# A change to a kernel

A Trainium2 kernel in raw Bass. Each change is traced through the code before it is run; then its result is given, and at the end why.

## The inputs

The reference program's inputs, by name, type and shape:

~~~text
x: float32 [64, 256, 256]
ctx_1024: float32 [64, 77, 256]
L0_attn_Wq: float32 [256, 128]
L0_attn_bq: float32 [128]
L0_attn_Wk: float32 [256, 128]
L0_attn_bk: float32 [128]
L0_attn_Wv: float32 [256, 128]
L0_attn_bv: float32 [128]
L0_attn_Wa: float32 [256, 1]
L0_attn_ba: float32 [1]
L0_attn_Wb: float32 [256, 1]
L0_attn_bb: float32 [1]
L0_attn_Wg: float32 [256, 128]
L0_attn_bg: float32 [128]
L0_attn_Wo: float32 [128, 256]
L0_attn_bo: float32 [256]
L0_ffn_clip_x: float32 [1]
L0_ffn_clip_down: float32 [1]
L0_ffn_w_gate: float32 [704, 256]
L0_ffn_w_up: float32 [704, 256]
L0_ffn_w_down: float32 [256, 704]
L1_attn_Wq: float32 [16, 16, 256]
L1_attn_bq: float32 [16, 16]
L1_attn_Wk: float32 [16, 16, 256]
L1_attn_bk: float32 [16, 16]
L1_attn_Wv: float32 [16, 16, 256]
L1_attn_bv: float32 [16, 16]
L1_attn_Wp: float32 [256, 256]
L1_attn_bp: float32 [256]
L1_xattn_Wq: float32 [256, 256]
L1_xattn_Wk: float32 [256, 256]
L1_xattn_Wv: float32 [256, 256]
L1_xattn_Wp: float32 [256, 256]
L1_xattn_focusing_factor: float32 []
L1_ffn_w_freq_real: float32 [256, 256]
L1_ffn_w_freq_imag: float32 [256, 256]
L1_ffn_bias: float32 [256]
~~~

## The kernel

This version passes the check below. Parts that the changes do not touch are left out, as marked.

~~~python
from contextlib import ExitStack
import concourse.bass as bass
from concourse import mybir
F32 = mybir.dt.float32
BF16 = mybir.dt.bfloat16
I32 = mybir.dt.int32
ALU = mybir.AluOpType
ACT = mybir.ActivationFunctionType
AX_X = mybir.AxisListType.X
RMAX = bass.bass_isa.ReduceOp.max
B = 64
T = 256
D = 256
C = 128
V = 77
I = 704
H = 16
HD = D // H
P = 128
NT = T // P
ND = D // P
NI = -(-I // P)
LASTI = I - (NI - 1) * P
PAIRS = B // 2
LEVELS = 6
KEEP = max(int(0.7 * HD), 1)
QMAX = 127.0
LN_EPS = 1e-5
EPS = 1e-6
MAGIC = 12582912.0
# ... lines 31 to 50 left out
        bq = sb("bq", [P, 1])
# ... lines 52 to 57 left out
        before = sb("before", [P, 3 * P])
# ... lines 59 to 65 left out
        xn = each("xn", [P, NT, D])
        xT = each("xT", [P, ND, T])
        cT = each("cT", [P, ND, V])
        stats = each("stats", [P, NT, 6])
        mv = each("mv", [P, NT, 2])
        rstd = each("rstd", [P, NT])
# ... lines 72 to 99 left out
        oT = each("oT", [C, T])
# ... lines 101 to 110 left out
        bank = [[ctx.enter_context(nc.psum_tensor(f"a_b{p}{k}", [P, 512], F32)) for k in range(2)]
                for p in range(CHAINS)]
# ... lines 113 to 115 left out
        s_x = [sem(f"x_in{p}") for p in range(CHAINS)]
        s_cx = [sem(f"ctx_in{p}") for p in range(CHAINS)]
        s_st = sem("stats")
        s_mv = sem("meanvar")
        s_ve = sem("vareps")
        s_rs = sem("rstd")
        s_xn = sem("xn")
        s_xbo = sem("xbo")
        s_tr = sem("xn_transposed")
        s_xT = sem("xT")
        s_cT = sem("cT")
        s_ctr = sem("ctx_transposed")
        s_pr = sem("projected")
# ... lines 129 to 168 left out
        s_P = sem("P")
# ... lines 170 to 173 left out
        s_sc = sem("scores")
        s_mx = sem("rowmax")
# ... lines 176 to 183 left out
        s_out = [sem(f"stored{p}") for p in range(CHAINS)]
# ... lines 185 to 277 left out
            def rsqrt(p, n):
                pool.wait_ge(s_mv, count(i, p, 2, n, 3))
                if n:
                    pool.wait_ge(s_xn, count(i, p, 2, n - 1, 3))
                pool.tensor_tensor(rstd[p][:, :], mv[p][:, :, 1], lneps[:, :], ALU.add).then_inc(s_ve, 1)
                pool.wait_ge(s_ve, count(i, p, 1, n, 3))
                pool.tensor_tensor(rstd[p][:, :], rstd[p][:, :], half[:, :], ALU.pow).then_inc(s_rs, 1)
# ... lines 285 to 381 left out
            def normed(dst, src, p, n):
                for t in range(NT):
                    dve.wait_ge(s_rs, count(i, p, 1, n, 3))
                    dve.tensor_scalar(dst[:, t, :], src[:, t, :], mv[p][:, t, 0:1], rstd[p][:, t:t + 1],
                                      ALU.subtract, ALU.mult).then_inc(s_xn, 1)
            def stat(src, p, n):
                for t in range(NT):
                    dve.bn_stats(stats[p][:, t, :], src[:, t, :]).then_inc(s_st, 1)
                dve.wait_ge(s_st, count(i, p, 2, n, 3))
                dve.memset(idle[p][:, :], 0.0)
                for t in range(NT):
                    dve.bn_aggr(mv[p][:, t, :], stats[p][:, t, :]).then_inc(s_mv, 1)
# ... lines 394 to 502 left out
            def turn(p, dst, src):
                for k in range(ND):
                    for t in range(NT):
                        last = pe.transpose(dst[:, k * T + t * P:k * T + (t + 1) * P],
                                            src[:, t, k * P:(k + 1) * P], ident[:, :])
                return last
# ... lines 509 to 653 left out
        down = sb("down", [P, ND, I])
# ... lines 655 to 657 left out
        bank = [ctx.enter_context(nc.psum_tensor(f"w_b{k}", [P, 512], F32)) for k in range(8)]
# ... lines 659 to 661 left out
        s_pe = sem("turned")
# ... lines 663 to 738 left out
        def turn(name, out, scale=1.0):
            def go(pe, b):
                for k in range(ND):
                    for o in range(ND):
                        last = pe.transpose(b[:, k * D + o * P:k * D + (o + 1) * P],
                                            square[name][:, o, k * P:(k + 1) * P], K.ident[:, :])
                return last
            jobs.append((go, lambda act, b: act.activation(out, b[:, :], ACT.Copy, scale=scale)))
# ... lines 747 to 807 left out
def phase_gate_up(nc, K, xn3, hs):
    with ExitStack() as ctx:
        def sb(name, shape, dt=F32):
            return ctx.enter_context(nc.sbuf_tensor("b_" + name, shape, dt))
        def sb2(name, shape, dt=F32):
            return [sb(f"{name}{p}", shape, dt) for p in range(2)]
        def sem(name):
            return ctx.enter_context(nc.semaphore("b_" + name))
        def sem2(name):
            return [sem(f"{name}{p}") for p in range(2)]
        BANKS = 3
        x = sb2("x", [P, NT, D])
        xq = sb2("xq", [P, NT, D])
        xT = sb2("xT", [P, ND, T], BF16)
# ... lines 822 to 836 left out
        s_x = sem2("x_in")
        s_q1 = sem2("clipped")
        s_q2 = sem2("rounded")
        s_tr = sem2("turned")
        s_xT = sem2("xT")
        s_gu = [sem2(f"gate_up{r}") for r in range(BANKS)]
        s_si = [sem2(f"silu{r}") for r in range(BANKS)]
        s_h = [sem2(f"h{r}") for r in range(BANKS)]
        s_pp = sem2("part")
        s_pk = sem2("peak")
        s_out = sem2("stored")
# ... lines 848 to 963 left out
def phase_self(nc, K, x2, hs, x4s):
    with ExitStack() as ctx:
        def sb(name, shape, dt=F32):
            return ctx.enter_context(nc.sbuf_tensor("c_" + name, shape, dt))
        def sb2(name, shape, dt=F32):
            return [sb(f"{name}{p}", shape, dt) for p in range(2)]
        def sem(name):
            return ctx.enter_context(nc.semaphore("c_" + name))
        def sem2(name):
            return [sem(f"{name}{p}") for p in range(2)]
        STEPS = H // 2
        NE = 4
# ... lines 976 to 978 left out
        srow = sb("srow", [P, 1, D])
        zero = sb("zero", [P, 1])
        idle = sb2("idle", [P, 1])
        h = sb2("h", [P, NI, T])
        hq = sb2("hq", [P, NI, T], BF16)
        x = sb2("x", [P, NT, D])
        x3 = sb2("x3", [P, NT, D])
        xb = sb2("xb", [P, NT, D])
        x4 = sb2("x4", [P, NT, D])
        xn = sb2("xn", [P, NT, D])
        xT = sb2("xT", [P, ND, T])
        stats = sb2("stats", [P, NT, 6])
        mv = sb2("mv", [P, NT, 2])
        rstd = sb2("rstd", [P, NT])
        qf = sb2("qf", [P, NT, D])
        Qs = sb2("Qs", [P, NT, H, P], BF16)
        Ks = sb("Ks", [P, NT, H, P], BF16)
        QS = sb2("QS", [P, H, T], BF16)
        KS = sb2("KS", [P, H, T], BF16)
        mr = sb2("mr", [P, NT, H])
        vs = sb2("vs", [P, NT, H, 32])
        E = [sb(f"E{n}", [P, 2, NT, T]) for n in range(NE)]
        MR = 6 * HD
        oT = sb2("oT", [P, 4, T])
        ro = sb2("ro", [P, NT, H])
        o = sb2("o", [P, NT, D])
        S = [ctx.enter_context(nc.psum_tensor(f"c_s{r}", [P, 1024], F32)) for r in range(2)]
        m0 = [ctx.enter_context(nc.psum_tensor(f"c_m0{p}", [P, 512], F32)) for p in range(2)]
        m1 = [ctx.enter_context(nc.psum_tensor(f"c_m1{p}", [P, 512], F32)) for p in range(2)]
# ... lines 1008 to 1010 left out
        s_h = sem2("h_in")
        s_x = sem2("x_in")
        s_h1 = sem2("h_clipped")
        s_h2 = sem2("h_rounded")
        s_hq = sem2("hq")
        s_dn = sem2("down")
        s_xs = sem2("down_scaled")
        s_x3 = sem2("x3")
        s_xb = sem2("residual_bias")
        s_bs = sem2("stats")
        s_mv = sem2("meanvar")
        s_ve = sem2("vareps")
        s_rs = sem2("rstd")
        s_xn = sem2("xn")
        s_tr = sem2("turned")
        s_xT = sem2("xT")
        s_vp = sem2("v_product")
        s_vs = sem2("v")
        s_qp = sem2("q_product")
        s_kp = sem2("k_product")
        s_qb = sem2("qk_biased")
        s_p1 = sem2("part1")
        s_r1 = sem2("rest1")
        s_p2 = sem2("part2")
        s_p3 = sem2("part3")
        s_sk = sem2("stacked")
        s_st = sem2("stack_turned")
        s_qe0 = sem2("stack_out_dve")
        s_qe1 = sem2("stack_out_act")
        s_mr = sem2("maxima_parts")
        s_s1 = [sem(f"scores_st{r}") for r in range(2)]
        s_mx = [sem(f"maxima{r}") for r in range(2)]
        s_mt = sem2("maxima_turned")
        s_qm = sem2("maxima_rows")
        s_s2 = [sem(f"scores_ts{r}") for r in range(2)]
        s_ex = [sem(f"exponentials{r}") for r in range(2)]
        s_av = [sem(f"weighted{n}") for n in range(NE)]
        s_ao = sem2("attention_out")
        s_oT = sem2("oT")
        s_ob = sem2("o_turned")
        s_ro = sem2("ro")
        s_o = sem2("o")
        s_pr = sem2("projected")
        s_x4 = sem2("x4")
        s_out = sem2("stored")
        block = ctx.enter_context(nc.Block())
        TURNS = 2
        PRE = 8
        @block.sync
        def _(sp):
            def load_h(p, b):
                sp.dma_start(h[p][:, :, :].rearrange("p j t -> p (j t)"),
                             hs[bass.ds(b, 1), :, :].rearrange("o p c -> p (o c)")).then_inc(s_h[p], 16)
            def load_x(p, b):
                sp.dma_start(x[p][:, :, :], rows(x2, b)).then_inc(s_x[p], 16)
            for p in range(2):
                load_h(p, p)
                load_x(p, p)
            with sp.Fori(0, PAIRS - 1) as i:
                for p in range(2):
                    sp.wait_ge(s_hq[p], i + 1)
                    load_h(p, 2 * i + 2 + p)
                    sp.wait_ge(s_x3[p], i + 1)
                    load_x(p, 2 * i + 2 + p)
                for p in range(2):
                    sp.wait_ge(s_x4[p], i + 1)
                    sp.dma_start(rows(x4s, 2 * i + p), x4[p][:, :, :]).then_inc(s_out[p], 16)
            for p in range(2):
                sp.wait_ge(s_x4[p], PAIRS)
# ... lines 1080 to 1085 stand in the diff
            pool.memset(half[:, :], -0.5).then_inc(s_c, 1)
            pool.memset(lneps[:, :], LN_EPS).then_inc(s_c, 1)
            for p in range(2):
                pool.memset(Qs[p][:, :, :, :], 0.0).then_inc(s_c, 1)
                pool.memset(vs[p][:, :, :, :], 0.0).then_inc(s_c, 1)
            pool.memset(Ks[:, :, :, :], 0.0).then_inc(s_c, 1)
            pool.memset(zero[:, :], 0.0).then_inc(s_c, 1)
            for p in range(2):
                pool.sem_inc(s_out[p], 16)
            pool.wait_ge(s_c, PRE)
# ... lines 1096 to 1107 stand in the diff
                pool.tensor_tensor(qh, qh, slot[0], ALU.subtract).then_inc(s_r1[p], 1)
                pool.wait_ge(s_r1[p], 2 * i + n + 1)
                pool.tensor_tensor(slot[1], qh, zero[:, :].unsqueeze(2).to_broadcast([P, NT * H, HD]),
                                   ALU.add).then_inc(s_p2[p], 1)
                pool.wait_ge(s_p2[p], 2 * i + n + 1)
# ... lines 1113 to 1175 stand in the diff
            def link(ins):
                nonlocal n
                n += 1
                ins.then_inc(s_ch, 1)
                dve.wait_ge(s_ch, n)
            dve.wait_ge(s_g, 1)
            link(dve.tensor_tensor(g[:, 1:2], g[:, 0:1], K.csig[:, 1:2], ALU.mult))
            link(dve.tensor_scalar(g[:, 1:2], g[:, 1:2], 1.0 / QMAX, None, ALU.mult))
# ... lines 1184 to 1293 stand in the diff
                for k in range(ND):
                    for t in range(NT):
                        last = pe.transpose(bank[p][:, k * T + t * P:k * T + (t + 1) * P],
                                            src[p][:, t, k * P:(k + 1) * P], K.ident[:, :])
                last.then_inc(s_tr[p], 1)
            def project(bank, p, w):
                for t in range(NT):
                    for k in range(ND):
# ... lines 1302 to 1308 stand in the diff
                    for hh in range(4):
                        for t in range(NT):
                            last = pe.transpose((m0, m1)[c % 2][p][:, :].bitcast(BF16)
# ... lines 1312 to 1416 stand in the diff
    with ExitStack() as ctx:
        def sb(name, shape, dt=F32):
            return ctx.enter_context(nc.sbuf_tensor("d_" + name, shape, dt))
        def each(name, shape, dt=F32):
            return [sb(f"{name}{p}", shape, dt) for p in range(CHAINS)]
        def sems(name):
            return [ctx.enter_context(nc.semaphore(f"d_{name}{p}")) for p in range(CHAINS)]
        KW = P + P // HD
        TURNS = 4
        SMALL = HD - KEEP
        half = sb("half", [P, NT])
        lneps = sb("lneps", [P, NT])
        idle = each("idle", [P, 1])
        x = each("x", [P, NT, D])
        x5 = each("x5", [P, NT, D])
        xb = each("xb", [P, NT, D])
        xn = each("xn", [P, NT, D])
        xT = each("xT", [P, ND, T])
        xo = each("xo", [P, NT, D])
        stats = each("stats", [P, NT, 6])
        mv = each("mv", [P, NT, 2])
        rstd = each("rstd", [P, NT])
# ... lines 1439 to 1444 left out
        kt = each("kt", [V, H, 8])
# ... lines 1446 to 1449 left out
        qt = each("qt", [P, NT * H, 8])
        qs = each("qs", [P, 4, NT])
        o = each("o", [P, NT, D])
        rz = each("rz", [P, NT, ND, P // HD])
        m0, m1 = [[ctx.enter_context(nc.psum_tensor(f"d_m{k}{p}", [P, 512], F32)) for p in range(CHAINS)]
                  for k in range(2)]
        s_c = ctx.enter_context(nc.semaphore("d_constants"))
        s_x = sems("x_in")
        s_cx = sems("ctx_in")
        s_bs = sems("stats")
        s_mv = sems("meanvar")
        s_ve = sems("vareps")
        s_rs = sems("rstd")
        s_xn = sems("xn")
        s_tr = sems("turned")
        s_xT = sems("xT")
# ... lines 1466 to 1482 left out
        s_pr = sems("projected")
        s_x5 = sems("x5")
        s_xb = sems("residual_bias")
        s_x6 = sems("result")
        s_out = sems("stored")
        block = ctx.enter_context(nc.Block())
        def y_of(p, t):
            return (m1, m0)[t][p][:, :].rearrange("p (k c) -> p k c", k=ND)
        @block.sync
        def _(sp):
            def load(p, b):
                sp.dma_start(x[p][:, :, :], rows(x4, b)).then_inc(s_x[p], 16)
# ... lines 1495 to 1497 left out
            def store(p, b):
                sp.dma_start(rows(out, b), xo[p][:, :, :]).then_inc(s_out[p], 16)
# ... lines 1500 to 1502 left out
            with sp.Fori(0, ROUNDS - 1) as i:
# ... lines 1504 to 1515 left out
            for p in range(CHAINS):
                sp.wait_ge(s_out[p], 16 * (ROUNDS + 1))
        @block.gpsimd
        def _(pool):
            pool.memset(half[:, :], -0.5).then_inc(s_c, 1)
            pool.memset(lneps[:, :], LN_EPS).then_inc(s_c, 1)
            for p in range(CHAINS):
                pool.sem_inc(s_x6[p], 1)
                pool.sem_inc(s_out[p], 16)
            pool.wait_ge(s_c, 2)
            def rsqrt(p, n):
                pool.wait_ge(s_mv[p], 4 * i + 2 * n + 2)
                if n:
                    pool.wait_ge(s_xn[p], 4 * i + 2)
                pool.tensor_tensor(rstd[p][:, :], mv[p][:, :, 1], lneps[:, :], ALU.add).then_inc(s_ve[p], 1)
                pool.wait_ge(s_ve[p], 2 * i + n + 1)
                pool.tensor_tensor(rstd[p][:, :], rstd[p][:, :], half[:, :], ALU.pow).then_inc(s_rs[p], 1)
# ... lines 1533 to 1546 left out
                def turned(p, n):
                    act.wait_ge(s_tr[p], TURNS * i + n + 1)
                    act.copy(xT[p][:, :, :], m0[p][:, :]).then_inc(s_xT[p], 1)
# ... lines 1550 to 1589 left out
            def stat(src, p, n):
                for t in range(NT):
                    dve.bn_stats(stats[p][:, t, :], src[:, t, :]).then_inc(s_bs[p], 1)
                dve.wait_ge(s_bs[p], 4 * i + 2 * n + 2)
                dve.memset(idle[p][:, :], 0.0)
                for t in range(NT):
                    dve.bn_aggr(mv[p][:, t, :], stats[p][:, t, :]).then_inc(s_mv[p], 1)
            def normed(src, p, n):
                for t in range(NT):
                    dve.wait_ge(s_rs[p], 2 * i + n + 1)
                    dve.tensor_scalar(xn[p][:, t, :], src[:, t, :], mv[p][:, t, 0:1], rstd[p][:, t:t + 1],
                                      ALU.subtract, ALU.mult).then_inc(s_xn[p], 1)
# ... lines 1602 to 1717 left out
            def turn(p, src):
                for k in range(ND):
                    for t in range(NT):
                        last = pe.transpose(m0[p][:, k * T + t * P:k * T + (t + 1) * P],
                                            src[p][:, t, k * P:(k + 1) * P], K.ident[:, :])
                last.then_inc(s_tr[p], 1)
            def project(p, w):
                for t in range(NT):
                    for k in range(ND):
                        last = pe.matmul(m1[p][:, t * D:(t + 1) * D], xT[p][:, k, t * P:(t + 1) * P],
                                         w[:, k, :], start=k == 0, stop=k == ND - 1)
                return last
# ... lines 1730 to 1789 left out
    K.hpeak = sb("hpeak", [P, 1])
    K.Wq = sb("Wq", [P, ND, D])
    K.Wk = sb("Wk", [P, ND, D])
    K.Wv = sb("Wv", [P, ND, D])
    K.Wp = sb("Wp", [P, ND, D])
    K.bq = sb("bq", [P, 1, D])
    K.bk = sb("bk", [P, 1, D])
    K.bv = sb("bv", [P, 1, D])
    K.bp = sb("bp", [P, 1, D])
    K.bf = sb("bf", [P, 1, D])
    K.Xq = sb("Xq", [P, ND, D])
    K.Xkv = sb("Xkv", [P, ND, 2 * D])
    K.Xp = sb("Xp", [P, ND, D])
    K.M = sb("M", [P, ND, D])
    K.wg = sb("wg", [P, ND, I], BF16)
    K.wu = sb("wu", [P, ND, I], BF16)
    K.wd = sb("wd", [P, NI, D], BF16)
    K.sgate = sb("sgate", [P, NI])
    K.sup = sb("sup", [P, NI])
    K.sdown = sb("sdown", [P, ND])
    K.srep = sb("srep", [P, ND, P])
    K.srow = sb("srow", [P, 1, D])
    K.clip = sb("clip", [P, 2])
    K.cexp = sb("cexp", [P, 2])
    K.csig = sb("csig", [P, 2])
    K.focus = sb("focus", [P, 1])
    K.rank = sb("rank", [P, 1, D], I32)
    K.magic = sb("magic", [P, 1])
    K.eps = sb("eps", [P, 1])
    K.one77 = sb("one77", [P, 1])
    K.heads = sb("heads", [P, P // HD, 1])
    K.blocks = sb("blocks", [P, P // HD, HD])
def build(nc, A, out):
    x2 = nc.dram_tensor("x2_scratch", (B, T, D), F32, kind="Internal").ap()
    xn3 = nc.dram_tensor("xn3_scratch", (B, T, D), F32, kind="Internal").ap()
    x4 = nc.dram_tensor("x4_scratch", (B, T, D), F32, kind="Internal").ap()
    hs = nc.dram_tensor("h_scratch", (B, P, NI * T), F32, kind="Internal").ap()
    numbers = range(min(nc.free_semaphores), max(nc.free_semaphores) + 1)
    with ExitStack() as ctx:
        def sb(name, shape, dt=F32):
            return ctx.enter_context(nc.sbuf_tensor("k_" + name, shape, dt))
        K = Kept()
        K.ident = sb("ident", [P, P])
        K.identb = sb("identb", [P, P], BF16)
        K.peak = sb("peak", [P, 1])
# ... lines 1835 to 1877 left out
~~~

## The check

Each version is built for the chip and then run in the instruction-level simulator with its race detector on. The run must end, and the outputs must be finite and agree with the reference within bounds. A version can fail by a data race, a semaphore race, a deadlock, NaN or inf, wrong values, a read of memory that it has not written, or a refusal by the build. The simulator fills memory that was never written with NaN and refuses most reads of bytes that still belong to an earlier tile. The race detector takes semaphore waits and drains, with what follows from them, as order. Queue order serves between TensorE's matmuls and transposes, except in the row-tile case below; on another engine it does not order a compute instruction's write after an earlier compute instruction's read, whatever the distance. It also counts as data races, when nothing orders them, two engines on one PSUM bank and 32-partition quadrant, reads included; two matmuls from different row tiles of one tiling mode into one bank and quadrant; and two Pool instructions in which different Q7 cores both read or both write the same 16 partitions, the cores being counted from each operand's start partition. A wait on an engine's compute instruction covers its earlier compute instructions. Most reads of SBUF or PSUM bytes last written under another tensor's name are refused, padding included.

## Change 1, to the kernel above

~~~diff
--- before.py
+++ after.py
@@ -1080,6 +1080,13 @@
                 sp.dma_start(rows(x4s, 2 * (PAIRS - 1) + p), x4[p][:, :, :]).then_inc(s_out[p], 16)
             for p in range(2):
                 sp.wait_ge(s_out[p], 16 * (PAIRS + 1))
+        def steps(engine, step):
+            step(0, 0, None, 0)
+            with engine.Fori(0, PAIRS - 1) as i:
+                step(1, i, 0, i)
+                step(0, i + 1, 1, i)
+            step(1, PAIRS - 1, 0, PAIRS - 1)
+            step(None, 0, 1, PAIRS - 1)
         @block.gpsimd
         def _(pool):
             pool.partition_all_reduce(g[:, 0:1], K.hpeak[:, :], P, RMAX).then_inc(s_g, 1)
@@ -1096,12 +1103,12 @@
             pool.memset(Ks[:, :, :, MR:MR + 3], 1.0).then_inc(s_c, 1)
             for p in range(2):
                 pool.memset(vs[p][:, :, :, HD:HD + 1], 1.0).then_inc(s_c, 1)
-            def rsqrt(p):
+            def rsqrt(p, i):
                 pool.wait_ge(s_mv[p], 2 * i + 2)
                 pool.tensor_tensor(rstd[p][:, :], mv[p][:, :, 1], lneps[:, :], ALU.add).then_inc(s_ve[p], 1)
                 pool.wait_ge(s_ve[p], i + 1)
                 pool.tensor_tensor(rstd[p][:, :], rstd[p][:, :], half[:, :], ALU.pow).then_inc(s_rs[p], 1)
-            def parts(p, stack, n, a, b, c):
+            def parts(p, i, stack, n, a, b, c):
                 qh = qf[p][:, :, :].rearrange("p t (h e) -> p (t h) e", h=H)
                 slot = [stack[:, :, :, s * HD:(s + 1) * HD].rearrange("p t h e -> p (t h) e") for s in (a, b, c)]
                 pool.wait_ge(s_p1[p], 2 * i + n + 1)
@@ -1113,63 +1120,72 @@
                 pool.tensor_tensor(slot[2], qh, slot[1], ALU.subtract).then_inc(s_p3[p], 1)
             with pool.Fori(0, PAIRS) as i:
                 for p in range(2):
-                    rsqrt(p)
-                for p in range(2):
-                    parts(p, Qs[p], 0, 0, 3, 5)
-                for p in range(2):
-                    parts(p, Ks, 1, 0, 1, 2)
-                for p in range(2):
+                    rsqrt(p, i)
+                    parts(p, i, Qs[p], 0, 0, 3, 5)
+                    parts(p, i, Ks, 1, 0, 1, 2)
                     pool.wait_ge(s_x3[p], i + 1)
                     pool.tensor_tensor(xb[p][:, :, :], x3[p][:, :, :], K.bp[:, :, :].to_broadcast([P, NT, D]),
                                        ALU.add).then_inc(s_xb[p], 1)
         @block.scalar
         def _(act):
             act.preload_act_table_set("natural_log_exp_and_others")
-            with act.Fori(0, PAIRS) as i:
-                for p in range(2):
-                    act.wait_ge(s_h2[p], i + 1)
-                    act.activation(hq[p][:, :, :], h[p][:, :, :], ACT.Identity,
-                                   bias=K.magic[:, :]).then_inc(s_hq[p], 1)
-                def turned(p, n, bank):
-                    act.wait_ge(s_tr[p], TURNS * i + n + 1)
-                    act.copy(xT[p][:, :, :], bank[p][:, :]).then_inc(s_xT[p], 1)
-                for p in range(2):
-                    turned(p, 0, m1)
-                def part1(p, stack, n):
-                    act.wait_ge(s_qb[p], 2 * i + n + 1)
-                    act.copy(stack[:, :, :, 0:HD].rearrange("p t h e -> p (t h) e"),
-                             qf[p][:, :, :].rearrange("p t (h e) -> p (t h) e", h=H)).then_inc(s_p1[p], 1)
-                def stack_out(p, n, dst):
-                    for c in (1, 3):
-                        act.wait_ge(s_st[p], 8 * i + 4 * n + c + 1)
-                        act.copy(dst[p][:, 4 * c:4 * c + 4, :], m1[p][:, :].bitcast(BF16)).then_inc(s_qe1[p], 1)
-                for p in range(2):
-                    part1(p, Qs[p], 0)
-                stack_out(0, 0, QS)
-                part1(0, Ks, 1)
-                stack_out(1, 0, QS)
-                stack_out(0, 1, KS)
-                act.wait_ge(s_st[0], 8 * i + 8)
-                act.wait_ge(s_sk[0], 4 * i + 4)
-                part1(1, Ks, 1)
-                stack_out(1, 1, KS)
-                for p in range(2):
-                    for c in range(4):
-                        act.wait_ge(s_mt[p], 4 * i + c + 1)
-                        act.copy(QS[p][MR:P, 4 * c:4 * c + 4, :],
-                                 (m0, m1)[c % 2][p][MR:P, :].bitcast(BF16)).then_inc(s_qm[p], 1)
-                for p in range(2):
-                    for u in range(STEPS):
-                        n = p * STEPS + u
-                        act.wait_ge(s_s2[u % 2], STEPS * i + n // 2 + 1)
-                        if n >= NE:
-                            act.wait_ge(s_av[n % NE], 4 * i + n // NE)
-                        act.activation(E[n % NE][:, :, :, :], S[u % 2][:, :], ACT.Exp).then_inc(s_ex[u % 2], 1)
-                    act.wait_ge(s_ao[p], i + 1)
-                    for c in range(2):
-                        act.copy(oT[p][:, 2 * c:2 * c + 2, :], (m0, m1)[c][p][:, :]).then_inc(s_oT[p], 1)
-                for p in range(2):
-                    turned(p, 1, m0)
+            def maxima_rows(p, i):
+                for c in range(4):
+                    act.wait_ge(s_mt[p], 4 * i + c + 1)
+                    act.copy(QS[p][MR:P, 4 * c:4 * c + 4, :],
+                             (m0, m1)[c % 2][p][MR:P, :].bitcast(BF16)).then_inc(s_qm[p], 1)
+            def h_integers(p, i):
+                act.wait_ge(s_h2[p], i + 1)
+                act.activation(hq[p][:, :, :], h[p][:, :, :], ACT.Identity,
+                               bias=K.magic[:, :]).then_inc(s_hq[p], 1)
+            def turned(p, i, n, bank):
+                act.wait_ge(s_tr[p], TURNS * i + n + 1)
+                act.copy(xT[p][:, :, :], bank[p][:, :]).then_inc(s_xT[p], 1)
+            def part1(p, i, stack, n):
+                act.wait_ge(s_qb[p], 2 * i + n + 1)
+                act.copy(stack[:, :, :, 0:HD].rearrange("p t h e -> p (t h) e"),
+                         qf[p][:, :, :].rearrange("p t (h e) -> p (t h) e", h=H)).then_inc(s_p1[p], 1)
+            def stack_out(p, i, n, dst):
+                for c in (1, 3):
+                    act.wait_ge(s_st[p], 8 * i + 4 * n + c + 1)
+                    act.copy(dst[p][:, 4 * c:4 * c + 4, :], m1[p][:, :].bitcast(BF16)).then_inc(s_qe1[p], 1)
+            def exponentials(p, i, us):
+                for u in us:
+                    n = p * STEPS + u
+                    act.wait_ge(s_s2[u % 2], STEPS * i + n // 2 + 1)
+                    if n >= NE:
+                        act.wait_ge(s_av[n % NE], 4 * i + n // NE)
+                    act.activation(E[n % NE][:, :, :, :], S[u % 2][:, :], ACT.Exp).then_inc(s_ex[u % 2], 1)
+            def output(p, i):
+                act.wait_ge(s_ao[p], i + 1)
+                for c in range(2):
+                    act.copy(oT[p][:, 2 * c:2 * c + 2, :], (m0, m1)[c][p][:, :]).then_inc(s_oT[p], 1)
+            def step(a, ia, b, ib):
+                first, second = a is not None, b is not None
+                if second:
+                    maxima_rows(b, ib)
+                if first:
+                    h_integers(a, ia)
+                if second:
+                    exponentials(b, ib, range(0, 4))
+                if first:
+                    turned(a, ia, 0, m1)
+                if second:
+                    exponentials(b, ib, range(4, 6))
+                if first:
+                    part1(a, ia, Qs[a], 0)
+                if second:
+                    exponentials(b, ib, range(6, 8))
+                if first:
+                    stack_out(a, ia, 0, QS)
+                    part1(a, ia, Ks, 1)
+                if second:
+                    output(b, ib)
+                if first:
+                    stack_out(a, ia, 1, KS)
+                if second:
+                    turned(b, ib, 1, m0)
+            steps(act, step)
         @block.vector
         def _(dve):
             n = 0
@@ -1184,110 +1200,113 @@
             link(dve.reciprocal(g[:, 2:3], g[:, 1:2]))
             link(dve.tensor_scalar(srow[:, 0, :], K.srow[:, 0, :], g[:, 1:2], None, ALU.mult))
             dve.wait_ge(s_c, PRE + 3)
-            def stat(src, p):
+            def rounded_h(p, i):
+                dve.wait_ge(s_h[p], 16 * i + 16)
+                dve.tensor_scalar(h[p][:, :, :], h[p][:, :, :], g[:, 2:3], QMAX, ALU.mult,
+                                  ALU.min).then_inc(s_h1[p], 1)
+                dve.wait_ge(s_h1[p], i + 1)
+                dve.tensor_scalar(h[p][:, :, :], h[p][:, :, :], -QMAX - 1.0, MAGIC, ALU.max,
+                                  ALU.add).then_inc(s_h2[p], 1)
+            def residual(p, i):
+                dve.wait_ge(s_dn[p], i + 1)
+                dve.tensor_tensor(x3[p][:, :, :], m0[p][:, :].rearrange("p (t d) -> p t d", t=NT),
+                                  srow[:, :, :].to_broadcast([P, NT, D]), ALU.mult).then_inc(s_xs[p], 1)
+                dve.wait_ge(s_xs[p], i + 1)
+                dve.wait_ge(s_x[p], 16 * i + 16)
+                dve.tensor_tensor(x3[p][:, :, :], x3[p][:, :, :], x[p][:, :, :], ALU.add).then_inc(s_x3[p], 1)
+                dve.wait_ge(s_x3[p], i + 1)
                 for t in range(NT):
-                    dve.bn_stats(stats[p][:, t, :], src[:, t, :]).then_inc(s_bs[p], 1)
+                    dve.bn_stats(stats[p][:, t, :], x3[p][:, t, :]).then_inc(s_bs[p], 1)
                 dve.wait_ge(s_bs[p], 2 * i + 2)
                 dve.memset(idle[p][:, :], 0.0)
                 for t in range(NT):
                     dve.bn_aggr(mv[p][:, t, :], stats[p][:, t, :]).then_inc(s_mv[p], 1)
-            def normed(src, p):
+            def normed(p, i):
                 for t in range(NT):
                     dve.wait_ge(s_rs[p], i + 1)
-                    dve.tensor_scalar(xn[p][:, t, :], src[:, t, :], mv[p][:, t, 0:1], rstd[p][:, t:t + 1],
+                    dve.tensor_scalar(xn[p][:, t, :], x3[p][:, t, :], mv[p][:, t, 0:1], rstd[p][:, t:t + 1],
                                       ALU.subtract, ALU.mult).then_inc(s_xn[p], 1)
-            with dve.Fori(0, PAIRS) as i:
-                for p in range(2):
-                    dve.wait_ge(s_h[p], 16 * i + 16)
-                    dve.tensor_scalar(h[p][:, :, :], h[p][:, :, :], g[:, 2:3], QMAX, ALU.mult,
-                                      ALU.min).then_inc(s_h1[p], 1)
-                for p in range(2):
-                    dve.wait_ge(s_h1[p], i + 1)
-                    dve.tensor_scalar(h[p][:, :, :], h[p][:, :, :], -QMAX - 1.0, MAGIC, ALU.max,
-                                      ALU.add).then_inc(s_h2[p], 1)
-                for p in range(2):
-                    dve.wait_ge(s_dn[p], i + 1)
-                    dve.tensor_tensor(x3[p][:, :, :], m0[p][:, :].rearrange("p (t d) -> p t d", t=NT),
-                                      srow[:, :, :].to_broadcast([P, NT, D]), ALU.mult).then_inc(s_xs[p], 1)
-                    dve.wait_ge(s_xs[p], i + 1)
-                    dve.wait_ge(s_x[p], 16 * i + 16)
-                    dve.tensor_tensor(x3[p][:, :, :], x3[p][:, :, :], x[p][:, :, :], ALU.add).then_inc(s_x3[p], 1)
-                    dve.wait_ge(s_x3[p], i + 1)
-                    stat(x3[p], p)
-                for p in range(2):
-                    normed(x3[p], p)
-                for p in range(2):
-                    dve.wait_ge(s_vp[p], i + 1)
-                    dve.tensor_tensor(vs[p][:, :, :, 0:HD],
-                                      m0[p][:, :].rearrange("p (t h e) -> p t h e", t=NT, h=H),
-                                      K.bv[:, :, :].rearrange("p o (h e) -> p o h e", h=H)
-                                      .to_broadcast([P, NT, H, HD]), ALU.add).then_inc(s_vs[p], 1)
-                def biased(p, n, bank, product, bias):
-                    dve.wait_ge(product[p], i + 1)
-                    dve.tensor_tensor(qf[p][:, :, :], bank[p][:, :].rearrange("p (t d) -> p t d", t=NT),
-                                      bias[:, :, :].to_broadcast([P, NT, D]), ALU.add).then_inc(s_qb[p], 1)
-                def copies(p, n, stack, twice, one):
-                    sl = stack[:, :, :, 0:MR].rearrange("p t h (s e) -> p (t h) s e", e=HD)
-                    if n:
-                        dve.wait_ge(s_p1[p], 2 * i + 2)
-                    else:
-                        dve.wait_ge(s_p1[p], 2 * i + 1)
-                    dve.tensor_copy(sl[:, :, twice, :], sl[:, :, 0:1, :].to_broadcast([P, NT * H, 2, HD])).then_inc(s_sk[p], 1)
-                    dve.wait_ge(s_p2[p], 2 * i + n + 1)
-                    dve.tensor_copy(sl[:, :, one[0], :], sl[:, :, one[1], :]).then_inc(s_sk[p], 1)
-                def stack_out(p, n, dst):
-                    for c in (0, 2):
-                        dve.wait_ge(s_st[p], 8 * i + 4 * n + c + 1)
-                        dve.tensor_copy(dst[p][:, 4 * c:4 * c + 4, :], m0[p][:, :].bitcast(BF16)).then_inc(s_qe0[p], 1)
-                for p in range(2):
-                    biased(p, 0, m1, s_qp, K.bq)
-                for p in range(2):
-                    copies(p, 0, Qs[p], slice(1, 3), (4, 3))
-                dve.wait_ge(s_p3[0], 2 * i + 1)
-                biased(0, 1, m0, s_kp, K.bk)
-                stack_out(0, 0, QS)
-                copies(0, 1, Ks, slice(3, 6, 2), (4, 1))
-                dve.wait_ge(s_p3[1], 2 * i + 1)
-                biased(1, 1, m0, s_kp, K.bk)
-                stack_out(1, 0, QS)
-                stack_out(0, 1, KS)
-                copies(1, 1, Ks, slice(3, 6, 2), (4, 1))
-                stack_out(1, 1, KS)
-                for p in range(2):
-                    for u in range(STEPS):
-                        n = p * STEPS + u
-                        dve.wait_ge(s_s1[u % 2], STEPS * i + n // 2 + 1)
-                        dve.tensor_reduce(mr[p][:, :, 2 * u:2 * u + 2].rearrange("p t h -> p h t"),
-                                          S[u % 2][:, :].rearrange("p (h t s) -> p h t s", h=2, t=NT),
-                                          axis=AX_X, op=ALU.max, negate=True).then_inc(s_mx[u % 2], 1)
-                    for r in range(2):
-                        dve.wait_ge(s_mx[r], STEPS * i + 4 * p + 4)
-                    mcol = [Qs[p][:, :, :, MR + a] for a in range(3)]
-                    dve.tensor_copy(mcol[0], mr[p][:, :, :]).then_inc(s_mr[p], 1)
-                    dve.wait_ge(s_mr[p], 5 * i + 1)
-                    dve.tensor_tensor(mr[p][:, :, :], mr[p][:, :, :], mcol[0], ALU.subtract).then_inc(s_mr[p], 1)
-                    dve.wait_ge(s_mr[p], 5 * i + 2)
-                    dve.tensor_copy(mcol[1], mr[p][:, :, :]).then_inc(s_mr[p], 1)
-                    dve.wait_ge(s_mr[p], 5 * i + 3)
-                    dve.tensor_tensor(mr[p][:, :, :], mr[p][:, :, :], mcol[1], ALU.subtract).then_inc(s_mr[p], 1)
-                    dve.wait_ge(s_mr[p], 5 * i + 4)
-                    dve.tensor_copy(mcol[2], mr[p][:, :, :]).then_inc(s_mr[p], 1)
-                for p in range(2):
-                    dve.wait_ge(s_ob[p], i + 1)
-                    ob = [b[p][:, :].rearrange("p (h r) -> p h r", r=32) for b in (m0, m1)]
-                    for t in range(NT):
-                        dve.reciprocal(ro[p][:, t, :], ob[t][:, :, HD]).then_inc(s_ro[p], 1)
-                    dve.wait_ge(s_ro[p], 2 * i + 2)
-                    for t in range(NT):
-                        dve.tensor_tensor(o[p][:, t, :].rearrange("p (h e) -> p h e", h=H), ob[t][:, :, 0:HD],
-                                          ro[p][:, t, :].unsqueeze(2).to_broadcast([P, H, HD]),
-                                          ALU.mult).then_inc(s_o[p], 1)
-                for p in range(2):
-                    dve.wait_ge(s_pr[p], i + 1)
-                    dve.wait_ge(s_xb[p], i + 1)
-                    dve.wait_ge(s_out[p], 16 * i + 16)
-                    dve.tensor_tensor(x4[p][:, :, :], m1[p][:, :].rearrange("p (t d) -> p t d", t=NT),
-                                      xb[p][:, :, :], ALU.add).then_inc(s_x4[p], 1)
+            def values(p, i):
+                dve.wait_ge(s_vp[p], i + 1)
+                dve.tensor_tensor(vs[p][:, :, :, 0:HD],
+                                  m0[p][:, :].rearrange("p (t h e) -> p t h e", t=NT, h=H),
+                                  K.bv[:, :, :].rearrange("p o (h e) -> p o h e", h=H)
+                                  .to_broadcast([P, NT, H, HD]), ALU.add).then_inc(s_vs[p], 1)
+            def biased(p, i, bank, product, bias):
+                dve.wait_ge(product[p], i + 1)
+                dve.tensor_tensor(qf[p][:, :, :], bank[p][:, :].rearrange("p (t d) -> p t d", t=NT),
+                                  bias[:, :, :].to_broadcast([P, NT, D]), ALU.add).then_inc(s_qb[p], 1)
+            def copies(p, i, n, stack, twice, one):
+                sl = stack[:, :, :, 0:MR].rearrange("p t h (s e) -> p (t h) s e", e=HD)
+                dve.wait_ge(s_p1[p], 2 * i + n + 1)
+                dve.tensor_copy(sl[:, :, twice, :], sl[:, :, 0:1, :].to_broadcast([P, NT * H, 2, HD])).then_inc(s_sk[p], 1)
+                dve.wait_ge(s_p2[p], 2 * i + n + 1)
+                dve.tensor_copy(sl[:, :, one[0], :], sl[:, :, one[1], :]).then_inc(s_sk[p], 1)
+            def stack_out(p, i, n, dst):
+                for c in (0, 2):
+                    dve.wait_ge(s_st[p], 8 * i + 4 * n + c + 1)
+                    dve.tensor_copy(dst[p][:, 4 * c:4 * c + 4, :], m0[p][:, :].bitcast(BF16)).then_inc(s_qe0[p], 1)
+            def maxima(p, i, us):
+                for u in us:
+                    n = p * STEPS + u
+                    dve.wait_ge(s_s1[u % 2], STEPS * i + n // 2 + 1)
+                    dve.tensor_reduce(mr[p][:, :, 2 * u:2 * u + 2].rearrange("p t h -> p h t"),
+                                      S[u % 2][:, :].rearrange("p (h t s) -> p h t s", h=2, t=NT),
+                                      axis=AX_X, op=ALU.max, negate=True).then_inc(s_mx[u % 2], 1)
+            def maxima_parts(p, i):
+                for r in range(2):
+                    dve.wait_ge(s_mx[r], STEPS * i + 4 * p + 4)
+                mcol = [Qs[p][:, :, :, MR + a] for a in range(3)]
+                dve.tensor_copy(mcol[0], mr[p][:, :, :]).then_inc(s_mr[p], 1)
+                dve.wait_ge(s_mr[p], 5 * i + 1)
+                dve.tensor_tensor(mr[p][:, :, :], mr[p][:, :, :], mcol[0], ALU.subtract).then_inc(s_mr[p], 1)
+                dve.wait_ge(s_mr[p], 5 * i + 2)
+                dve.tensor_copy(mcol[1], mr[p][:, :, :]).then_inc(s_mr[p], 1)
+                dve.wait_ge(s_mr[p], 5 * i + 3)
+                dve.tensor_tensor(mr[p][:, :, :], mr[p][:, :, :], mcol[1], ALU.subtract).then_inc(s_mr[p], 1)
+                dve.wait_ge(s_mr[p], 5 * i + 4)
+                dve.tensor_copy(mcol[2], mr[p][:, :, :]).then_inc(s_mr[p], 1)
+            def normalised(p, i):
+                dve.wait_ge(s_ob[p], i + 1)
+                ob = [b[p][:, :].rearrange("p (h r) -> p h r", r=32) for b in (m0, m1)]
+                for t in range(NT):
+                    dve.reciprocal(ro[p][:, t, :], ob[t][:, :, HD]).then_inc(s_ro[p], 1)
+                dve.wait_ge(s_ro[p], 2 * i + 2)
+                for t in range(NT):
+                    dve.tensor_tensor(o[p][:, t, :].rearrange("p (h e) -> p h e", h=H), ob[t][:, :, 0:HD],
+                                      ro[p][:, t, :].unsqueeze(2).to_broadcast([P, H, HD]),
+                                      ALU.mult).then_inc(s_o[p], 1)
+            def result(p, i):
+                dve.wait_ge(s_pr[p], i + 1)
+                dve.wait_ge(s_xb[p], i + 1)
+                dve.wait_ge(s_out[p], 16 * i + 16)
+                dve.tensor_tensor(x4[p][:, :, :], m1[p][:, :].rearrange("p (t d) -> p t d", t=NT),
+                                  xb[p][:, :, :], ALU.add).then_inc(s_x4[p], 1)
+            def step(a, ia, b, ib):
+                first, second = a is not None, b is not None
+                if first:
+                    rounded_h(a, ia)
+                    residual(a, ia)
+                    normed(a, ia)
+                    values(a, ia)
+                    biased(a, ia, m1, s_qp, K.bq)
+                    copies(a, ia, 0, Qs[a], slice(1, 3), (4, 3))
+                    dve.wait_ge(s_p3[a], 2 * ia + 1)
+                    biased(a, ia, m0, s_kp, K.bk)
+                    stack_out(a, ia, 0, QS)
+                    copies(a, ia, 1, Ks, slice(3, 6, 2), (4, 1))
+                    stack_out(a, ia, 1, KS)
+                    maxima(a, ia, range(0, 2))
+                if second:
+                    normalised(b, ib)
+                if first:
+                    maxima(a, ia, range(2, 6))
+                if second:
+                    result(b, ib)
+                if first:
+                    maxima(a, ia, range(6, 8))
+                    maxima_parts(a, ia)
+            steps(dve, step)
         @block.tensor
         def _(pe):
             def turn(p, bank, src):
@@ -1302,7 +1321,30 @@
                         last = pe.matmul(bank[p][:, t * D:(t + 1) * D], xT[p][:, k, t * P:(t + 1) * P],
                                          w[:, k, :], start=k == 0, stop=k == ND - 1)
                 return last
-            def turn_stack(p, n, stack):
+            def down(p, i):
+                pe.wait_ge(s_hq[p], i + 1)
+                for t in range(NT):
+                    for j in range(NI):
+                        last = pe.matmul(m0[p][:, t * D:(t + 1) * D], hq[p][:, j, t * P:(t + 1) * P],
+                                         K.wd[:, j, :], start=j == 0, stop=j == NI - 1)
+                last.then_inc(s_dn[p], 1)
+            def turn_norm(p, i):
+                pe.wait_ge(s_xn[p], 2 * i + 2)
+                turn(p, m1, xn)
+            def qkv(p, i):
+                pe.wait_ge(s_xT[p], TURNS * i + 1)
+                project(m0, p, K.Wv).then_inc(s_vp[p], 1)
+                project(m1, p, K.Wq).then_inc(s_qp[p], 1)
+                pe.wait_ge(s_vs[p], i + 1)
+                project(m0, p, K.Wk).then_inc(s_kp[p], 1)
+            def turn_stack(p, i, n, stack):
+                pe.wait_ge(s_p3[p], 2 * i + n + 1)
+                pe.wait_ge(s_sk[p], 4 * i + 2 * n + 2)
+                if n:
+                    pe.wait_ge(s_qe0[p], 4 * i + 2)
+                    pe.wait_ge(s_qe1[p], 4 * i + 2)
+                else:
+                    pe.wait_ge(s_qb[p], 2 * i + 2)
                 for c in range(4):
                     if c >= 2:
                         pe.wait_ge((s_qe0, s_qe1)[c % 2][p], 4 * i + 2 * n + 1)
@@ -1312,105 +1354,107 @@
                                                 [:, hh * T + t * P:hh * T + (t + 1) * P],
                                                 stack[:, t, 4 * c + hh, :], K.identb[:, :])
                     last.then_inc(s_st[p], 1)
-            with pe.Fori(0, PAIRS) as i:
-                for p in range(2):
-                    pe.wait_ge(s_hq[p], i + 1)
-                    for t in range(NT):
-                        for j in range(NI):
-                            last = pe.matmul(m0[p][:, t * D:(t + 1) * D], hq[p][:, j, t * P:(t + 1) * P],
-                                             K.wd[:, j, :], start=j == 0, stop=j == NI - 1)
-                    last.then_inc(s_dn[p], 1)
-                for p in range(2):
-                    pe.wait_ge(s_xn[p], 2 * i + 2)
-                    turn(p, m1, xn)
-                for p in range(2):
-                    pe.wait_ge(s_xT[p], TURNS * i + 1)
-                    project(m0, p, K.Wv).then_inc(s_vp[p], 1)
-                    project(m1, p, K.Wq).then_inc(s_qp[p], 1)
-                for p in range(2):
-                    pe.wait_ge(s_vs[p], i + 1)
-                    project(m0, p, K.Wk).then_inc(s_kp[p], 1)
-                for p in range(2):
-                    pe.wait_ge(s_qb[p], 2 * i + 2)
-                    pe.wait_ge(s_p3[p], 2 * i + 1)
-                    pe.wait_ge(s_sk[p], 4 * i + 2)
-                    turn_stack(p, 0, Qs[p])
-                for p in range(2):
-                    pe.wait_ge(s_p3[p], 2 * i + 2)
-                    pe.wait_ge(s_sk[p], 4 * i + 4)
-                    pe.wait_ge(s_qe0[p], 4 * i + 2)
-                    pe.wait_ge(s_qe1[p], 4 * i + 2)
-                    turn_stack(p, 1, Ks)
-                for p in range(2):
-                    pe.wait_ge(s_qe0[p], 4 * i + 4)
-                    pe.wait_ge(s_qe1[p], 4 * i + 4)
-                    for u in range(STEPS):
-                        n = p * STEPS + u
-                        gg, r = u // 2, u % 2
-                        if n >= 2:
-                            pe.wait_ge(s_mx[r], STEPS * i + n // 2)
-                        for a in range(2):
-                            for t in range(NT):
-                                last = pe.matmul(S[r][:, a * 512 + t * T:a * 512 + (t + 1) * T],
-                                                 QS[p][:, 2 * u + a, t * P:(t + 1) * P], KS[p][:, 2 * u + a, :],
-                                                 start=True, stop=True)
-                        last.then_inc(s_s1[r], 1)
-                for p in range(2):
-                    pe.wait_ge(s_mr[p], 5 * i + 5)
-                    for c in range(4):
-                        if c >= 2:
-                            pe.wait_ge(s_qm[p], 4 * i + c - 1)
-                        for hh in range(4):
-                            for t in range(NT):
-                                last = pe.transpose((m0, m1)[c % 2][p][MR:P, :].bitcast(BF16)
-                                                    [:, hh * T + t * P:hh * T + (t + 1) * P],
-                                                    Qs[p][:, t, 4 * c + hh, MR:P], K.identb[:, :])
-                        last.then_inc(s_mt[p], 1)
-                def weigh(n):
-                    p, u = n // STEPS, n % STEPS
-                    gg, r = u // 2, u % 2
-                    pe.wait_ge(s_ex[r], STEPS * i + n // 2 + 1)
+            def scores(p, i, us):
+                for u in us:
+                    n, r = p * STEPS + u, u % 2
+                    if u >= 2:
+                        pe.wait_ge(s_mx[r], STEPS * i + n // 2)
                     for a in range(2):
-                        j = 2 * r + a
                         for t in range(NT):
-                            last = pe.matmul((m0, m1)[gg // 2][p][32 * j:32 * j + 32, (gg % 2) * T:(gg % 2 + 1) * T],
-                                             vs[p][:, t, 4 * gg + j, :], E[n % NE][:, a, t, :],
-                                             start=t == 0, stop=t == NT - 1, skip_group_check=True)
-                    last.then_inc(s_av[n % NE], 1)
-                    if u == STEPS - 1:
-                        pe.wait_ge(s_av[n % NE], 4 * i + n // NE + 1)
-                        pe.nop().then_inc(s_ao[p], 1)
-                for n in range(2 * STEPS + 1):
-                    if n < 2 * STEPS:
-                        p, u = n // STEPS, n % STEPS
-                        gg, r = u // 2, u % 2
-                        if u == 0:
-                            pe.wait_ge(s_qm[p], 4 * i + 4)
-                        if n < 2:
-                            pe.wait_ge(s_mx[r], STEPS * i + STEPS)
-                        else:
-                            pe.wait_ge(s_ex[r], STEPS * i + n // 2)
-                        for a in range(2):
-                            for t in range(NT):
-                                last = pe.matmul(S[r][:, a * 512 + t * T:a * 512 + (t + 1) * T],
-                                                 KS[p][:, 2 * u + a, t * P:(t + 1) * P], QS[p][:, 2 * u + a, :],
-                                                 start=True, stop=True)
-                        last.then_inc(s_s2[r], 1)
-                    if n >= 1:
-                        weigh(n - 1)
-                for p in range(2):
-                    pe.wait_ge(s_oT[p], 2 * i + 2)
-                    for t in range(NT):
-                        for gg in range(4):
-                            last = pe.transpose((m0, m1)[t][p][:, gg * P:(gg + 1) * P],
-                                                oT[p][:, gg, t * P:(t + 1) * P], K.ident[:, :])
-                    last.then_inc(s_ob[p], 1)
-                for p in range(2):
-                    pe.wait_ge(s_o[p], 2 * i + 2)
-                    turn(p, m0, o)
-                for p in range(2):
-                    pe.wait_ge(s_xT[p], TURNS * i + 2)
-                    project(m1, p, K.Wp).then_inc(s_pr[p], 1)
+                            last = pe.matmul(S[r][:, a * 512 + t * T:a * 512 + (t + 1) * T],
+                                             QS[p][:, 2 * u + a, t * P:(t + 1) * P], KS[p][:, 2 * u + a, :],
+                                             start=True, stop=True)
+                    last.then_inc(s_s1[r], 1)
+            def turn_maxima(p, i):
+                pe.wait_ge(s_mr[p], 5 * i + 5)
+                for c in range(4):
+                    if c >= 2:
+                        pe.wait_ge(s_qm[p], 4 * i + c - 1)
+                    for hh in range(4):
+                        for t in range(NT):
+                            last = pe.transpose((m0, m1)[c % 2][p][MR:P, :].bitcast(BF16)
+                                                [:, hh * T + t * P:hh * T + (t + 1) * P],
+                                                Qs[p][:, t, 4 * c + hh, MR:P], K.identb[:, :])
+                    last.then_inc(s_mt[p], 1)
+            def weigh(p, i, u):
+                n, gg, r = p * STEPS + u, u // 2, u % 2
+                pe.wait_ge(s_ex[r], STEPS * i + n // 2 + 1)
+                for a in range(2):
+                    j = 2 * r + a
+                    for t in range(NT):
+                        last = pe.matmul((m0, m1)[gg // 2][p][32 * j:32 * j + 32, (gg % 2) * T:(gg % 2 + 1) * T],
+                                         vs[p][:, t, 4 * gg + j, :], E[n % NE][:, a, t, :],
+                                         start=t == 0, stop=t == NT - 1, skip_group_check=True)
+                last.then_inc(s_av[n % NE], 1)
+            def attend(p, i, us):
+                for u in us:
+                    n, r = p * STEPS + u, u % 2
+                    if u == 0:
+                        pe.wait_ge(s_qm[p], 4 * i + 4)
+                    if u < 2:
+                        pe.wait_ge(s_mx[r], STEPS * i + 4 * p + 4)
+                    else:
+                        pe.wait_ge(s_ex[r], STEPS * i + n // 2)
+                    for a in range(2):
+                        for t in range(NT):
+                            last = pe.matmul(S[r][:, a * 512 + t * T:a * 512 + (t + 1) * T],
+                                             KS[p][:, 2 * u + a, t * P:(t + 1) * P], QS[p][:, 2 * u + a, :],
+                                             start=True, stop=True)
+                    last.then_inc(s_s2[r], 1)
+                    if u >= 1:
+                        weigh(p, i, u - 1)
+            def attended(p, i):
+                weigh(p, i, STEPS - 1)
+                n = p * STEPS + STEPS - 1
+                pe.wait_ge(s_av[n % NE], 4 * i + n // NE + 1)
+                pe.nop().then_inc(s_ao[p], 1)
+            def turn_back(p, i):
+                pe.wait_ge(s_oT[p], 2 * i + 2)
+                for t in range(NT):
+                    for gg in range(4):
+                        last = pe.transpose((m0, m1)[t][p][:, gg * P:(gg + 1) * P],
+                                            oT[p][:, gg, t * P:(t + 1) * P], K.ident[:, :])
+                last.then_inc(s_ob[p], 1)
+            def turn_output(p, i):
+                pe.wait_ge(s_o[p], 2 * i + 2)
+                turn(p, m0, o)
+            def project_output(p, i):
+                pe.wait_ge(s_xT[p], TURNS * i + 2)
+                project(m1, p, K.Wp).then_inc(s_pr[p], 1)
+            def step(a, ia, b, ib):
+                first, second = a is not None, b is not None
+                if second:
+                    turn_maxima(b, ib)
+                    attend(b, ib, range(0, 2))
+                if first:
+                    down(a, ia)
+                if second:
+                    attend(b, ib, range(2, 4))
+                if first:
+                    turn_norm(a, ia)
+                if second:
+                    attend(b, ib, range(4, 6))
+                if first:
+                    qkv(a, ia)
+                if second:
+                    attend(b, ib, range(6, 8))
+                    attended(b, ib)
+                if first:
+                    turn_stack(a, ia, 0, Qs[a])
+                if second:
+                    turn_back(b, ib)
+                if first:
+                    turn_stack(a, ia, 1, Ks)
+                    scores(a, ia, range(0, 3))
+                if second:
+                    turn_output(b, ib)
+                if first:
+                    scores(a, ia, range(3, 5))
+                if second:
+                    project_output(b, ib)
+                if first:
+                    scores(a, ia, range(5, 8))
+            steps(pe, step)
 def phase_last(nc, A, K, x4, out):
     CHAINS = 4
     ROUNDS = 2 * PAIRS // CHAINS
~~~

### Trace

1. The diff, in order.
 - A new `steps` helper runs `step(0,0,None,0)`, then a loop of `step(1,i,0,i)` and `step(0,i+1,1,i)`, then `step(1,31,0,31)` and `step(None,0,1,31)`.
 - Pool: `rsqrt` and `parts` take `i`. The per-pair order becomes all of p=0, then all of p=1 (`rstd`, `Qs`, `Ks`, `qf`, `xb`).
 - ACT: cut into functions, and `step` interleaves pair element a's front half with b's back half (`hq`, `xT`, `QS`, `KS`, `E`, `oT`, `m0`, `m1`, `S`). The waits `s_st[0] >= 8i+8` and `s_sk[0] >= 4i+4` go.
 - DVE: the same split (`h`, `x3`, `mv`, `vs`, `qf`, `mr`, `o`, `x4`).
 - PE: the same split. Waits move into `turn_stack`, `scores`, `attend`, `attended`, and the old block ahead of the first scores is rewritten.

2. Counts across steps. `s_ex[r]` is awaited at `STEPS * i + n // 2 + 1` with n = 8p+u. For i=0, p=0 that gives 1..4 and for p=1 5..8; at i=1, p=0 it starts at 9. Elements run 0,1,0,1, so the count grows in order. `s_mx[r]` has 4 increments per element, and `attend` at u<2 asks for 8i+4p+4, the exact total after that element's maxima. `s_av[n % NE]` gets 4 per i, and n=15 at i=31 asks for 128, the last value. `s_tr` has two turns per i, awaited at 2i+1 and 2i+2. The counts agree.

3. Are the shared `S[0]` and `S[1]` safe at each handover? `scores` waits only `if u >= 2`. Before u=0,1 the last readers are the exponentials of b at u=6,7. `attend` u=7 runs `weigh(6)`, which waits on `s_ex[0]`, and `attended` runs `weigh(7)`, which waits on `s_ex[1]`; both precede `scores(a)`. In the other direction `attend` waits for all four maxima per r. Closed both ways.

4. `E` slots: for p=0, n<4 has no `s_av` wait. The previous readers are `weigh` of p=1, u=4..7, at i-1. ACT ran `output(1,i-1)`, which waits on `s_ao[1]`, and that nop follows a wait on `s_av[3]` for the last matmul, which covers the earlier ones. Closed.

5. `Ks` is one buffer for both elements. ACT's `part1(1,i,Ks,1)` could overwrite it while PE transposes element 0's. ACT first ran `stack_out(0,i,1,KS)`, whose c=3 wait is 8i+8, PE's last stack turn. PE itself had waited on `s_p3` 2i+2 and `s_sk` 4i+4. Pool and DVE writes follow `s_p1`. The two removed ACT waits are thus replaced.

6. Could the new interleave deadlock? Steady trip, a=1, b=0: ACT's `h_integers` needs DVE's `rounded_h`, first in the DVE step. PE `attend(2,4)` precedes `turn_norm`, as `exponentials(0..3)` precedes `turned(a)`. PE `turn_back` needs `output(b)`, behind `part1(a,Ks)`, whose `s_qb` comes from DVE after Pool's `s_p3` 2i+1, which needs nothing from PE beyond `qkv`. PE `turn_output` needs `normalised(b)`, after DVE's `maxima(0,2)`; PE has issued u=0,1,2. PE `project_output` needs `turned(b,1)`, behind the KS copies, already fed. DVE's `result(b)` waits on `s_pr`, after `scores` u=3,4, whose waits are met by `maxima` u=1,2. SP loads for i+1 precede its `s_x4` waits. No cycle appears.

7. Waits that left with the old PE block. Before its first scores the old code had `pe.wait_ge(s_qe0[p], 4 * i + 4)` and `pe.wait_ge(s_qe1[p], 4 * i + 4)`. In the new code `scores` has neither. `turn_stack` with n=1 waits for 4i+2 at entry and `4 * i + 2 * n + 1` = 4i+3 at c=2 (`s_qe0`) and c=3 (`s_qe1`). The fourth increment of each semaphore, the `KS` copies of c=2 and c=3, is awaited by no printed line. Is each ordered some other way?

8. c=2, by DVE, heads 8..11 of `KS`, read at u=4,5. `scores` u=4 waits on `s_mx[0]`, incremented by a DVE `maxima` that stands after `stack_out(a,ia,1,KS)`. A wait on that later DVE instruction covers the copy. Closed.

9. c=3, by ACT, heads 12..15: `act.copy(dst[p][:, 12:16, :], m1[p]...)` with `s_qe1`. PE reads `KS[p][:, 2 * u + a, :]` with heads 12..15 at u=6,7. In a middle step ACT's order is `stack_out(a, ia, 1, KS)` then `turned(b, ib, 1, m0)`, and PE runs `project_output(b, ib)`, which waits on `s_xT[b]` 2i+2, before `scores(a, ia, range(5, 8))`. That orders the copy in steps having a b. At i=31, `step(1,31,0,31)` has one too.

10. The first step is `step(0, 0, None, 0)`: `second` is false and `project_output` is skipped. PE runs turn_stack 0, turn_stack 1, then scores 0..7. At u=6 it waits on `s_mx[0] >= 3`, at u=7 on `s_mx[1] >= 3`. DVE's `maxima` waits on `s_s1` and its `stack_out` on `s_st`. Its last wait implying ACT progress is `s_p1[0] >= 2` in `copies` (with Pool's `s_p2` behind it), before ACT's KS copies. ACT's c=3 copy waits on `s_st[0] >= 8` and raises `s_qe1[0]` to 4, which nobody consults. No wait orders ACT's write of `KS[0][:, 12:16, :]` before PE's read at u=6,7. PE's c=3 wait reached only 3, the c=1 copy.

11. A second face of it: in the next step PE's `turn_maxima(0,0)` waits on `s_mr[0] >= 5`, a DVE count, and at c=1 writes `m1[0][96:128]`, the bank and quadrant from which ACT's c=3 copy reads. This too lacks an ACT wait. The Trainium skill's PSUM page says two engines on one bank and quadrant must be kept apart by semaphores.

12. Same-element bank reuse elsewhere: `down(0,i+1)` rewrites `m0[0]` after the `s_xT` wait of `project_output(0,i)`, and `turn_norm` rewrites `m1[0]` after an `s_xn` wait that stands behind DVE's `result`. `vs` is rewritten after `s_vp`, which covers the earlier weighting. All hold.

13. Weighing. The c=3 copy likely ends in time, because DVE reductions separate the PE scores, so unwritten `KS` data need not be read. The race detector goes by semaphore order, and the missing edge in the opening step is there on every schedule. A data race on `KS[0]`, between ACT and PE, is the forecast.

Verdict before the run: it fails with a data race (chance of passing: 6 in 100).

### Result

The version failed with a data race.

~~~text
RaceCondition: Single-core race (core 0)
READ(c_KS0) without proper synchronization with prior op WRITE(c_KS0) which is Activation instruction #2019, but this READ is only synchronized with Activation instructions through #2018.
Prior Instruction I-2868 : ACT TensorCopy wait:S[c_stack_turned0]>=8 out=[dt.bfloat16@c_KS0_set+3072:[[4096, 128], [1, 1024]]] in=[dt.bfloat16@c_m10_set:[[1024, 128], [1, 1024]]]  update:S[c_stack_out_act0]++1
Current Instruction I-3667 :  PE Matmult wait:S[c_maxima0]>=3 out=[dt.float32@c_s0_set:[[1024, 128], [1, 256]]] in=[dt.bfloat16@c_KS0_set+3072:[[4096, 128], [1, 256]], dt.bfloat16@c_QS0_set+3072:[[4096, 128], [1, 128]]] start_tensor_calc=True stop_tensor_calc=True tile_size=(128, 128) tile_position=(0, 0) 
~~~

## Trying a fix

Steps 7 and 10 found it. The message's `S[c_stack_turned0]>=8` copy into `c_KS0` at +3072 is step 7's unawaited fourth `s_qe1` increment; the read behind `S[c_maxima0]>=3` is `scores` at u=6. Both dropped waits must return before u=0, which also cures step 11's bank.

~~~diff
--- before.py
+++ after.py
@@ -1358,4 +1358,7 @@
                 for u in us:
                     n, r = p * STEPS + u, u % 2
+                    if u == 0:
+                        pe.wait_ge(s_qe0[p], 4 * i + 4)
+                        pe.wait_ge(s_qe1[p], 4 * i + 4)
                     if u >= 2:
                         pe.wait_ge(s_mx[r], STEPS * i + n // 2)
~~~

Each semaphore gets four increments per element, so 4i+4 covers all `QS` and `KS` copies before the first score, and PE's later `turn_maxima` inherits that order. No cycle arises: the last copies need only `s_st` 8i+7 and 8i+8, already raised by the n=1 `turn_stack`, and ACT has passed `output(b)` by its c=3 wait. The remaining risk is a second race in the new interleave that this one hid; recounting the banks and buffers found none. Chance of passing: 88 in 100.

The patched version passed the check.

The run confirms the waits and finds no cycle; it was not made on a chip. The patch cures the fault, with more order than needed: "Both dropped waits must return before u=0" is false. `s_qe1` alone, at u=6, orders both the read and step 11's bank, since the `s_mx[0]` wait at u=2 already covers DVE's copies. Given up is the possible overlap of scores u=0 and 1 with DVE's c=2 copy, and of the early scores with ACT's c=3 copy: u=0 to 5 in the first step, u=0 to 4 in the steps with a b.

## Why change 1 failed

The rule, from the check: a PE read must be ordered by a semaphore after the ACT write of the same bytes. Before the change, the old PE block's `pe.wait_ge(s_qe1[p], 4 * i + 4)` ahead of the scores gave that order in every trip, the first included.

A chip has the same missing order: the Trainium skill's architecture page says engines run in parallel and synchronize only through semaphores. Wrong values for heads 12 to 15 are possible there; this was not run on a chip.

The trace in hindsight. Steps 7, 9 and 10 decided it, by comparing the trips with a b against the first step without one. One sentence of step 10 is false, without changing its forecast: DVE's last wait implying ACT progress is not `s_p1[0] >= 2`. The `s_s1` waits in `maxima` come later and follow PE's `s_qe1[0] >= 3` wait, so they imply ACT's c=1 copy into `KS[0]`, still one short of the c=3 copy. The message's "through #2018", just before #2019, agrees.

The second fault, in step 11, is real by the printed lines: `turn_maxima(0,0)` at c=1 writes `m1[0]` from partition 96 with no wait on ACT's c=3 copy out of that bank. The failing run did not report it; the race on `KS[0]` came first. The patched version lacks it, because its `s_qe1` wait in `scores` comes before `turn_maxima`. Its run also bears out the counts and the absence of deadlock argued in steps 2 and 6.

To carry over. When a loop is software-pipelined into steps with optional halves, trace the first and the last step, where one half is absent, and check for each removed wait whether the order that replaces it rests on the absent half. Count each evacuation semaphore up to the increment whose bytes the consumer reads; where no wait on it reaches that count, another wait must cover the copy, as `s_mx[0]` does for DVE's.
